# A change to a kernel

A Trainium2 kernel in raw Bass. Each change is traced through the code before it is run; then its result is given, and at the end why.

## The inputs

From the reference program:

~~~python
kernel_name = 'mk_gnn_resnorm_d1_gnn_r8_35aaa1'
_drawn_inputs = setup_inputs
def setup_inputs(seed: int=0):
    np.random.seed(seed)
    _w = jnp.asarray
    def _rec_inputs():
        import jax
        import jax.numpy as jnp
        _gk = jax.random.key(seed)
        x = -0.0005121 + 1.001 * jax.random.normal(jax.random.fold_in(_gk, 1), (6250, 64), jnp.float32)
        src = jax.random.randint(jax.random.fold_in(_gk, 2), (200000,), 0, 6250, jnp.int32)
        dst = jax.random.randint(jax.random.fold_in(_gk, 3), (200000,), 0, 6250, jnp.int32)
        _o = jnp.argsort(dst, stable=True)
        src = src[_o]
        dst = dst[_o]
        edge_attr_64 = -9.77346e-05 + 0.999888 * jax.random.normal(jax.random.fold_in(_gk, 12), (200000, 64), jnp.float32)
        return (x, src, dst, edge_attr_64)
    x, src, dst, edge_attr_64 = _rec_inputs()
    def _L0_gnn_setup():
        import jax, jax.numpy as jnp
        import numpy as np
        N_NODES = 6250
        N_EDGES = 100000
        D_EDGE = 64
        D_NODE = 64
        D_IN = 2 * D_EDGE + D_NODE
        D_HID = 256
        D_OUT = 64
        key = jax.random.key(seed)
        ks = jax.random.split(key, 6)
        node_feat = jax.random.normal(ks[0], (N_NODES, D_NODE), dtype=jnp.float32)
        edge_feat = jax.random.normal(ks[1], (N_EDGES, D_EDGE), dtype=jnp.float32)
        senders = jax.random.randint(ks[2], (N_EDGES,), 0, N_NODES, dtype=jnp.int32)
        receivers = jax.random.randint(ks[3], (N_EDGES,), 0, N_NODES, dtype=jnp.int32)
        W1 = jax.random.normal(ks[4], (D_IN, D_HID), dtype=jnp.float32) * (1.0 / np.sqrt(D_IN))
        b1 = jnp.zeros((D_HID,), dtype=jnp.float32)
        W2 = jax.random.normal(ks[5], (D_HID, D_OUT), dtype=jnp.float32) * (1.0 / np.sqrt(D_HID))
        b2 = jnp.zeros((D_OUT,), dtype=jnp.float32)
        return {'node_feat': node_feat, 'edge_feat': edge_feat, 'senders': senders, 'receivers': receivers, 'W1': W1, 'b1': b1, 'W2': W2, 'b2': b2}
    _L0_gnn_all = _L0_gnn_setup()
    _L0_gnn_in = {k: v for k, v in _L0_gnn_all.items() if k in ('W1', 'b1', 'W2', 'b2')}
    del _L0_gnn_all
    return {'x': x, 'src': src, 'dst': dst, 'edge_attr_64': edge_attr_64, 'L0_gnn_W1': _L0_gnn_in['W1'], 'L0_gnn_b1': _L0_gnn_in['b1'], 'L0_gnn_W2': _L0_gnn_in['W2'], 'L0_gnn_b2': _L0_gnn_in['b2']}
def setup_inputs(seed=0):
    import zlib
    import numpy as np
    out = dict(_drawn_inputs(seed))
    spreads = {'L0_gnn_b1': (0.0, 0.355), 'L0_gnn_b2': (0.0, 0.281)}
    factors = {}
    for name, (base, spread) in spreads.items():
        noise = np.random.default_rng([zlib.crc32(name.encode()), seed]).standard_normal(out[name].shape)
        drawn = base * np.exp(spread * noise) if base else spread * noise
        out[name] = jnp.asarray(drawn.astype(out[name].dtype))
    for name, factor in factors.items():
        out[name] = (out[name] * factor).astype(out[name].dtype)
    return out
~~~

## The kernel

This version passes the check below. Parts that the changes do not touch are left out, as marked.

~~~python
import struct
from contextlib import ExitStack, contextmanager
import concourse.bass as bass
from concourse import mybir
from concourse.alu_op_type import AluOpType as ALU
N_NODES = 6250
N_EDGES = 200000
D = 64
D_HID = 256
P = 128
EPS = 1e-05
COLS = 16
QUAD = 4
QUADS = COLS // QUAD
CHUNK = P * COLS
N_CHUNKS = -(-N_EDGES // CHUNK)
LAST_EDGES = N_EDGES - (N_CHUNKS - 1) * CHUNK
HALVES = 2
HALF = COLS // HALVES
# ... lines 20 to 24 left out
assert N_CHUNKS % 2 == 0 and LAST_EDGES % QUAD == 0 and PAD <= LAST_EDGES and 0 < LAST_ROWS < P
# ... lines 26 to 29 left out
assert TABLE_ROWS >= N_NODES + P and TABLE_ROWS % P == 0
NT = N_NODES // P
N_TILES = NT + 1
REST = N_NODES - NT * P
GT = 4
assert NT % (2 * GT) == 0
# ... lines 36 to 41 stand in the diff
GROUP_NODES = 313
SLOT_GROUPS = -(-N_NODES // GROUP_NODES)
NODE_PAIRS = SLOT_GROUPS // 2
PAIR_NODES = 2 * GROUP_NODES
HOMES = (8,) * MINI
SHARED = SLOTS - sum(HOMES)
HOME_AT = [SLOT_GROUPS * sum(HOMES[:k]) for k in range(MINI + 1)]
SHARED_TILE = HOME_AT[MINI] // P
COLUMN_TILES, HOME_FIRST, SHARED_FIRST, USED_FROM, USED = [], [], [], [], []
for k in range(MINI):
# ... lines 52 to 55 left out
    shared_ahead = (P * len(together) + own + HOMES[k] * SLOT_GROUPS - others, together + home, others, P * len(together) + own, others)
    width, tiles, start, own_at, shared_at = homes_ahead if own + HOMES[k] * SLOT_GROUPS > P * len(home) else min(homes_ahead, shared_ahead)
# ... lines 58 to 63 left out
COLUMN_FROM = [sum(COLUMN_SLOTS[:k]) for k in range(MINI + 1)]
WIDEST = max(USED)
TILE_COLUMNS = [[(k, tiles.index(t)) for k, tiles in enumerate(COLUMN_TILES) if t in tiles] for t in range(NODE_PAIRS)]
HOT_ROW = 106
HOT = -(-GROUP_NODES // HOT_ROW) * HOT_ROW
SUMS = 14
SHARE_CHUNKS = N_CHUNKS - FIRST - SUMS
SHARE_PAIRS = SHARE_CHUNKS // 2
TILES = SHARE_CHUNKS * MINIS
ALL_TILES = NODE_PAIRS * TILES
# ... lines 74 to 77 left out
SUM_FROM = []
# ... lines 79 to 87 left out
assert 2 * SHARED == 4 * HOMES[0] == P // LOADS
PART_TILES = max(b - a for a, b in zip(PART_FROM, PART_FROM[1:]))
SLOT_W = 3 * D + 2
OH_BUFS = 24
ROUND = 4
BY_SCALAR = 1
BY_VECTOR = ROUND - BY_SCALAR
APARTS = 2
BATCHES_OF_RANKS = 2
BATCH_CHUNKS = SHARE_CHUNKS // BATCHES_OF_RANKS
BATCH_TILES = BATCH_CHUNKS * MINIS
RANKS = SLOT_GROUPS * BATCH_TILES
GROUPS_IN_BANK = 512 // BATCH_TILES
RANK_BANKS = [(a, min(GROUPS_IN_BANK, SLOT_GROUPS - a)) for a in range(0, SLOT_GROUPS, GROUPS_IN_BANK)]
# ... lines 102 to 108 stand in the diff
POW = 60
def build(nc, x, src, dst, edges, w1, b1, w2, b2, consts, out):
    fp32 = mybir.dt.float32
    bf16 = mybir.dt.bfloat16
    i32 = mybir.dt.int32
    i16 = mybir.dt.int16
# ... lines 115 to 118 left out
    slot_tab = nc.dram_tensor("slot_tiles", (NODE_PAIRS, P, TILES * SLOT_W), bf16, kind="Internal").ap()
    in_tab = nc.dram_tensor("in_table", (TABLE_ROWS, D), fp32, kind="Internal").ap()
    with ExitStack() as ctx:
        def sb(name, shape, dt=fp32):
            return ctx.enter_context(nc.sbuf_tensor(name, shape, dt))
        def ps(name, shape):
            return ctx.enter_context(nc.psum_tensor(name, shape, fp32))
        def sem(name):
            return ctx.enter_context(nc.semaphore(name))
# ... lines 128 to 140 left out
        nothing = sb("nothing", [P, 6 * D], bf16)
        ones_bf = sb("ones_bf", [P, P], bf16)
        slot = sb("slot", [P, SHARE_CHUNKS + 1, SHARE])
        share_nodes = sb("share_nodes", [P, SHARE_CHUNKS + 1, SHARE, 2], bf16)
        fullest = sb("fullest", [P, BATCHES_OF_RANKS])
        over = sb("over", [P, BATCHES_OF_RANKS])
        is_wide = sb("is_wide", [P, 1])
        spare_row = sb("spare_row", [P, 1])
        ident_bf = sb("ident_bf", [P, P], bf16)
        ident_h = sb("ident_h", [P, P], fp16)
        ident_64 = sb("ident_64", [P, P], bf16)
        ones = sb("ones", [P, P])
# ... lines 153 to 189 left out
        with ExitStack() as early:
            def sb_early(name, shape, dt=fp32):
                return early.enter_context(nc.sbuf_tensor(name, shape, dt))
            rows_i1 = sb_early("rows_i1", [N_CHUNKS, CHUNK], i32)
            share_code = sb_early("share_code", [P, MINI, TILES], i16)
            node_i = sb_early("node_i", [P, MINI, TILES], i32)
            from_group = sb_early("from_group", [P, MINI, SLOT_GROUPS + 1, BATCH_TILES], bf16)
            in_group = sb_early("in_group", [P, MINI, SLOT_GROUPS, BATCH_TILES], bf16)
            surplus = sb_early("surplus", [P, MINI, SLOT_GROUPS])
            earlier = sb_early("earlier", [P, MINI + 1, SLOT_GROUPS])
            earlier_bf = sb_early("earlier_bf", [P, MINI, SLOT_GROUPS], bf16)
            with ExitStack() as first:
                rows_i = [first.enter_context(nc.sbuf_tensor("rows_i0", [N_CHUNKS, CHUNK], i32)), rows_i1]
# ... lines 203 to 209 stand in the diff
                    "p (k t) -> p k t", t=BATCH_TILES) for j in range(7))
        with ExitStack() as middle:
            def sb_middle(name, shape, dt=fp32):
                return middle.enter_context(nc.sbuf_tensor(name, shape, dt))
            with ExitStack() as sharing:
                to_slot = [sharing.enter_context(nc.sbuf_tensor(f"to_slot{m}", [P, COLUMN_FROM[MINI]], bf16)) for m in range(MINIS)]
                slots_out = [sharing.enter_context(nc.sbuf_tensor(f"slots_out{b}", [P, NODE_PAIRS, MINIS, SLOT_W], bf16))
                             for b in range(2)]
            to_node = sb_middle("to_node", [P, OH_BUFS, HOT], bf16)
# ... lines 219 to 222 left out
            used = (OH_BUFS + APARTS) * HOT // 2 + RING * PART_TILES + 2 * GROUP_NODES + NT // GT * (GT // 2) * P + P
            room_left = MINIS * COLUMN_FROM[MINI] // 2 + NODE_PAIRS * MINIS * SLOT_W - used
# ... lines 225 to 237 left out
        psum = ps("psum", [P, 8, 512])
        bank = [psum[:, n, :] for n in range(8)]
        ps_nodes = bank[0]
        ps_pay = bank[1]
        ps_win = [[bank[2 + b][D * h:D * (h + 1), 0:WINDOW] for h in range(HALVES)] for b in range(2)]
        ps_share = bank[4:8]
        ps_y = bank[2:4]
        ps_back = [bank[2 + b][:, 2 * P:4 * P] for b in range(2)]
        ps_hid = [bank[4 + 2 * b:6 + 2 * b] for b in range(2)]
        ps_groups = [bank[4 + 2 * k:6 + 2 * k] for k in range(2)]
        ps_turned = ps_pay[:, 0:2 * P]
        ps_fold = [bank[n][D:2 * D, 0:GROUP_NODES] for n in (3, 2)]
        s_cst = sem("s_cst")
        s_row = [sem(f"s_row{n}") for n in range(2)]
        s_w = sem("s_w")
        s_x = sem("s_x")
# ... lines 254 to 262 stand in the diff
        s_cleared = sem("s_cleared")
        s_from_group = sem("s_from_group")
        s_in_group = sem("s_in_group")
        s_masked = sem("s_masked")
        s_group = sem("s_group")
        s_placed = sem("s_placed")
# ... lines 269 to 271 left out
        s_pre = sem("s_pre")
# ... lines 273 to 277 left out
        s_rows_code = [sem(f"s_rows_code{n}") for n in range(2)]
        s_rows_rest = sem("s_rows_rest")
        s_over = sem("s_over")
# ... lines 281 to 333 left out
        s_ag = sem("s_ag")
        s_mv = sem("s_mv")
        s_rs = sem("s_rs")
        s_ln = sem("s_ln")
        s_out = sem("s_out")
# ... lines 339 to 348 stand in the diff
        block = ctx.enter_context(nc.Block())
        class Mode:
            def __init__(self, n, cols=COLS, window=False, share=False, sums=False, only=0):
                self.n, self.cols, self.window, self.share, self.sums, self.only = n, cols, window, share, sums, only
                self.quads = [(QUAD * q, min(QUAD, cols - QUAD * q)) for q in range(-(-cols // QUAD))]
        EARLY = Mode(0, window=True)
        SHARING = Mode(0, SHARE_FROM, window=True, share=True)
        SUMMING = Mode(0, window=True, sums=True)
        FINAL = Mode(0, COLS - QUAD, window=True, sums=True)
        BY_DST = Mode(1)
        SHARE_BY_SRC = Mode(0, only=SHARE_FROM)
        END_SHARE = FIRST + SHARE_CHUNKS
        SCATTERED = 16 * ((SHARE_FROM * SHARE_CHUNKS + COLS * (N_CHUNKS - SHARE_CHUNKS) - QUAD) // OUT_TABLES + 1)
        assert END_SHARE % 2 == 0
# ... lines 363 to 370 left out
        def targets_no(c, mode):
            if isinstance(c, int) and c <= END_SHARE:
                return c + 1 + (1 if c > 0 else 0)
            if mode is SHARING:
                return c + 2
            return c + 2 + (c - END_SHARE if mode.sums else SUMS)
        def quad_buf(q, b, mode):
            return b if mode is SHARING else q % 2
        def scatter_turn(c, t, mode):
            return quad_no(c, mode) + t // OUT_TABLES
        def quad_rows(n, q):
            h, js = QUAD * q // HALF, slice(QUAD * q % HALF, QUAD * q % HALF + QUAD)
            return (rows_code[n][:, :].rearrange("c (h j p) -> c h p j", h=HALVES, p=P)[:, h, :, js],
# ... lines 384 to 394 stand in the diff
                    chunk(2 * i + b + FIRST, i + FIRST // 2, b, SHARING, 2 * i + b)
            with e.Fori(0, SHARE_PAIRS - apart) as i:
                pair(i)
            for i in range(apart):
                if between is not None:
                    between(i)
                pair(SHARE_PAIRS - apart + i)
        def is_final(c):
            return isinstance(c, int) and c == N_CHUNKS - 1
        def summing_loop(e, chunk):
            jump = e.mark_branch_hint_location()
            for u in range(SUMS):
                c = END_SHARE + u
                chunk(c, c // 2, c % 2, FINAL if is_final(c) else SUMMING, u)
# ... lines 409 to 415 left out
        ROUNDS = -(-NODE_PAIRS // 2)
# ... lines 417 to 428 left out
        def unit_tiles(u, q):
            lead = 0 if u == 0 else LEAD // 2 if u == SUMS - 1 else LEAD
            first = SUM_FROM[u] + lead * q
# ... lines 432 to 473 left out
        def _(e):
# ... lines 475 to 487 left out
            def load_chunk(d, b, pads=1, at=None):
                first, parts_of = d * CHUNK, ((P, HALF), (P, HALF))
# ... lines 490 to 499 left out
            def load_tiles(g, p, a, z):
# ... lines 501 to 503 left out
                both, shared = 2 * HOMES[0], 2 * SHARED
# ... lines 505 to 512 left out
            def step(c, i, b, mode, at):
                if not (isinstance(c, int) and c + 2 >= N_CHUNKS):
                    e.wait_ge(s_rest, c + 3)
                    load_chunk(c + 2, b, at=at if mode.share else None)
                if mode.share:
                    for a, z in STORES:
                        e.wait_ge(s_slot_ev, CHUNK_ROUNDS * at + ROUNDS * (MINIS - 1) + -(-z // 2) + BANKS)
                        e.dma_start(slot_tab[a:z, :, bass.ds(at * (MINIS * SLOT_W), MINIS * SLOT_W)].rearrange("g p w -> p g w"),
                                    slots_out[b][:, a:z, :, :].rearrange("p g m w -> p g (m w)")).then_inc(s_slot_out[b], 16)
                if mode.sums:
                    for k in range(RING, PARTS * NODE_PAIRS):
                        if SUM_FROM[at] < first_tile(k - RING + 1) <= SUM_FROM[at + 1]:
                            e.wait_ge(s_tile, first_tile(k - RING + 1) + OH_BUFS)
                            load_part(k // PARTS, k % PARTS)
# ... lines 527 to 567 left out
            e.wait_ge(s_pre, PRE_FLAG)
            again = e.value_load(flag_i[0:1, 0:1], min_val=0, max_val=1)
            with if_again(e, "sync", again, jump):
# ... lines 571 to 587 left out
                e.wait_ge(s_rest, 2 * N_CHUNKS + SHARE_CHUNKS + 2)
# ... lines 589 to 591 left out
            def group(g, b):
# ... lines 593 to 597 left out
        def _(e):
# ... lines 599 to 608 left out
            def add_chunk(c, i, b, mode, at):
                e.wait_ge(s_tgt, targets_no(c, mode))
                for t in range(mode.cols):
# ... lines 612 to 616 left out
                    if mode.window:
# ... lines 618 to 621 left out
                        e.indirect_dma_start(out_tab, at, payload[b][:, t, :], None,
                                             element_offset=k * TABLE_ROWS * D, compute_op=ALU.add).then_inc(s_tab[k], 16)
                    else:
                        e.wait_ge(s_in, 16 * (COLS * (c - N_CHUNKS) + t + 1))
                        e.nop(nofuse=True)
                        e.indirect_dma_start(in_tab if mode is BY_DST else out_tab, at, payload[b][:, t, :], None,
                                             compute_op=ALU.add).then_inc(s_in, 16)
# ... lines 629 to 639 left out
            e.wait_ge(s_pre, PRE_FLAG)
            again = e.value_load(flag_i[0:1, 0:1], min_val=0, max_val=1)
            with if_again(e, "gpsimd", again, jump):
# ... lines 643 to 647 left out
                e.wait_ge(s_in, 16 * (COLS * (N_CHUNKS + SHARE_CHUNKS) + 1))
                e.sem_inc(s_ina, 1)
                e.sem_inc(s_agg, 1)
            def group(g, b):
# ... lines 652 to 662 left out
        def _(e):
            e.dma_start(cst[:, :], consts).then_inc(s_cst, 16)
            e.wait_ge(s_pre, 1)
            e.sem_inc(s_ev, 2)
            def code_rows(n, q):
                code, own = quad_rows(n, q)
                e.activation(code, own, ACT.Copy, bias=float(CODE)).then_inc(s_rows_code[n], 1)
# ... lines 670 to 679 left out
            def split_hi(i, c, b):
                e.wait_ge(s_feat[b], 32 * (i + 1))
                e.wait_ge(s_quad, QUADS * c + 1)
# ... lines 683 to 690 left out
            def slots(i, s, b, rounds):
                for r in rounds:
                    if r == 0:
                        e.wait_ge(s_slot_out[b], 16 * len(STORES) * (i + 1 - FIRST // 2))
# ... lines 695 to 700 left out
            def share_columns():
                e.activation(share_code[:, :, :].rearrange("p k (c m) -> p k c m", m=MINIS),
                             cols_f[0][:, FIRST:END_SHARE, SHARE_FROM:COLS].rearrange("p c (m k) -> p k c m", m=MINIS),
                             ACT.Copy, bias=float(CODE)).then_inc(s_share_f, 1)
# ... lines 705 to 720 left out
            def chunk(c, i, b, mode, at, ahead=True):
# ... lines 722 to 724 left out
                ahead = ahead and not is_final(c)
# ... lines 726 to 728 left out
                for q in range(QUADS):
                    if q < len(mode.quads):
                        payload_quad(c, b, mode, q)
                    if q == 1 and mode.sums and turned_at(at) is not None:
                        out_of_transposes(turned_at(at))
                    first_sums = mode.sums and at == 0
                    if first_sums and q == QUADS - 1:
# ... lines 736 to 741 stand in the diff
                        put_sums(before, q - 2, c)
                    if ahead and not first_sums and q == 0:
                        split_mid(c + 1, 1 - b)
            def out_of_transposes(g):
                e.wait_ge(s_xt, g + 1)
# ... lines 747 to 763 left out
            def tiles_to_nodes(u, q):
# ... lines 765 to 769 left out
                for part in range(len(ends) + 1):
                    if part:
                        flush(ends[part - 1] // TILES - 1)
                    mine = [divmod(n, TILES) for n in range(cuts[part], min(cuts[part + 1], ALL_TILES)) if by_scalar(n)]
# ... lines 774 to 778 left out
            def flush(g):
                e.wait_ge(s_tile, tile_no(g, TILES) + OH_BUFS)
# ... lines 781 to 786 left out
            def put_sums(g, h, c):
                e.wait_ge(s_fold, 2 * g + (h + 2))
                both = h if is_last(g) else 0
                e.activation(aggT[D:2 * D, bass.ds(g * PAIR_NODES + GROUP_NODES * h, GROUP_NODES)], ps_fold[(c + both) % 2],
# ... lines 791 to 795 left out
            split_mid(0, 0)
            code_rows(0, 1)
            def places(n):
                for k in range(MINI):
                    for a, (g, w) in enumerate(RANK_BANKS):
# ... lines 801 to 808 stand in the diff
            jump = summing_loop(e, chunk)
            flush(NODE_PAIRS - 1)
            for h in range(2):
                put_sums(NODE_PAIRS - 1, h, N_CHUNKS)
            e.wait_ge(s_pre, PRE_FLAG)
# ... lines 814 to 843 left out
            def group(g, b):
# ... lines 845 to 853 left out
        def _(e):
            steps = [0]
            def step(ins):
                steps[0] += 1
                ins.then_inc(s_pre, 1)
                e.wait_ge(s_pre, steps[0])
            e.memset(zeros[:, :, :], 0.0).then_inc(s_zero, 1)
            e.memset(ones[:, :], 1.0).then_inc(s_one, 1)
            e.memset(minus_half[:, :], -0.5)
            step(e.memset(win_at[:, :, :], 0))
            for s, first in ((s_wadd, 1), (s_rest, 2), (s_quad, QUADS + 1),
                             (s_tile, OH_BUFS), (s_slot, CHUNK_ROUNDS), (s_slot_ev, BANKS), (s_fold, 1), (s_folded, 1), (s_to_node_act, 1),
                             (s_slot_out[0], 16 * len(STORES)), (s_slot_out[1], 16 * len(STORES))):
                e.sem_inc(s, first)
            e.wait_ge(s_cst, 16)
            e.tensor_copy(ident_bf[:, :], ident).then_inc(s_one, 1)
# ... lines 870 to 882 left out
            e.tensor_scalar(spare_row[:, :], part_no, float(SPARE), None, ALU.add).then_inc(s_one, 1)
            def code_rows(q):
                code, own = quad_rows(0, q)
                e.tensor_scalar(code, own, CODE, None, ALU.add).then_inc(s_rows_rest, 1)
# ... lines 887 to 897 left out
            code_rows(2)
            e.wait_ge(s_te, BATCHES)
            e.wait_ge(s_one, 6)
            step(e.tensor_scalar(cols_code[0][:, :, :], cols_f[0][:, :, :], float(CODE), None, ALU.add))
            e.wait_ge(s_b, 1)
            lows = HALVES * N_CHUNKS
            step(e.tensor_copy(base[:, :, :].rearrange("p h c -> p (h c)"), bank[7][:, 0:lows]))
            step(e.tensor_copy(win_at[:, 1:, :].rearrange("p c h -> p h c"),
                               bank[7][0:1, 0:lows].rearrange("p (h c) -> p h c", h=HALVES)))
            step(e.tensor_reduce(is_wide[:, :], bank[7][:, lows:lows + HALVES], AX.X, ALU.max))
            step(e.tensor_scalar(is_wide[:, :], is_wide[:, :], 0.5, None, ALU.is_gt))
            step(e.tensor_scalar(shift[:, :], is_wide[:, :], float(1 << 14), None, ALU.mult))
            assert steps[0] == PRE_EARLY, steps
            def relative_to_window(h):
                cols = slice(HALF * h, HALF * (h + 1))
# ... lines 913 to 918 stand in the diff
                    from_code, = struct.unpack("<f", struct.pack("<I", CODE + g * GROUP_NODES << 16))
                    last = e.tensor_scalar(from_group[:, :, g, :], share_code[:, :, tiles].bitcast(bf16), from_code, None, ALU.is_ge)
                return last
            def ranks_ahead(c, q):
                if (c, q) == (0, 1):
# ... lines 924 to 949 stand in the diff
                for k in range(1, MINI):
                    step(e.tensor_tensor(earlier[0:BATCH_TILES, k + 1, :], earlier[0:BATCH_TILES, k, :], surplus[0:BATCH_TILES, k, :],
                                         ALU.add))
                e.tensor_reduce(fullest[0:BATCH_TILES, n:n + 1], earlier[0:BATCH_TILES, MINI, :], AX.X, ALU.max)
                step(e.tensor_copy(earlier_bf[0:BATCH_TILES, 1:MINI, :], earlier[0:BATCH_TILES, 1:MINI, :]))
                assert steps[0] == PRE_EARLIER[n], (n, steps)
            def mask_ranks(n):
# ... lines 957 to 978 stand in the diff
                step(last)
                for k in range(MINI):
                    last = e.scalar_tensor_tensor(by_chunk[:, k, :, :], at_home[:, k, :].rearrange("p (c m) -> p c m", m=MINIS),
                                                  float(HOME_FIRST[k] - HOMES[k]),
                                                  past_home[:, k, :].rearrange("p (c m) -> p c m", m=MINIS), ALU.add, ALU.add)
# ... lines 984 to 1005 stand in the diff
                e.wait_ge(s_over, 1)
                step(e.tensor_reduce(shift[:, :], ps_over, AX.X, ALU.max))
                step(e.tensor_scalar(shift[:, :], shift[:, :], 0.5, None, ALU.is_gt))
            def flags():
                step(e.tensor_tensor(shift[:, :], shift[:, :], is_wide[:, :], ALU.max))
                step(e.tensor_copy(flag_i[:, :], shift[:, :]))
                assert steps[0] == PRE_FLAG, steps
                step(e.tensor_scalar(shift[:, :], shift[:, :], float(1 << 24), None, ALU.mult))
                step(e.tensor_scalar(pair_first, pair_first, shift[:, 0:1], None, ALU.add))
            def split_rest(c, b, halves=None):
                at = slice(0, COLS) if halves is None else slice(HALF * halves[0], HALF * halves[0] + HALF)
                if halves is None or halves == (0,):
# ... lines 1018 to 1020 left out
                last = e.tensor_tensor(rest[:, at, :], feat[b][:, at, :], parts[b][:, at, 1:1 + D], ALU.subtract)
# ... lines 1022 to 1036 left out
            def add_window(c, b, ats, h):
                if h == 0:
                    e.wait_ge(s_quad, QUADS * c + 5)
                e.wait_ge(s_wadd, HALVES * c + h + 2)
                at = ats[h]
                e.tensor_tensor(aggT[0:D, bass.ds(at, WINDOW)], aggT[0:D, bass.ds(at, WINDOW)],
                                ps_win[1 - b][h], ALU.add).then_inc(s_wadd, 1)
# ... lines 1044 to 1049 left out
            def to_slots(s, m, columns):
                for k in columns:
                    if k == 0:
                        e.wait_ge(s_slot, CHUNK_ROUNDS * s + ROUNDS * (m + 1))
                        e.nop(nofuse=True)
                    at = COLUMN_FROM[k] + USED_FROM[k]
                    last = e.tensor_scalar(to_slot[m][:, at:at + USED[k]], iota_h[:, 0:USED[k]],
                                           slot[:, bass.ds(s, 1), MINI * m + k:MINI * m + k + 1].rearrange("p a k -> p (a k)"),
                                           None, ALU.is_equal)
                if MINI - 1 in columns:
                    last.then_inc(s_to_slot, 1)
            def relative(g, p):
# ... lines 1062 to 1064 left out
                e.scalar_tensor_tensor(slot_rel[ring_buf(g, p)][:, 0:n], slots_in[ring_buf(g, p)][:, 0:n, 3 * D],
                                       pair_first[:, bass.ds(g, 1)], slots_in[ring_buf(g, p)][:, 0:n, 3 * D + 1],
                                       ALU.subtract, ALU.add).then_inc(s_slot_rel, 1)
            def tiles_to_nodes(tiles):
                for g, i in (divmod(n, TILES) for n in tiles):
                    p = part_of(i)
                    if (g, i) == (0, 0):
                        e.wait_ge(s_slot, CHUNK_ROUNDS * (SHARE_CHUNKS + 1))
# ... lines 1073 to 1089 left out
            def targets(c, b, d, mode, columns=None):
                first, n = columns or (mode.only, mode.cols)
                e.wait_ge(s_ev, quad_no(c, mode) + n // QUAD + 2)
                e.wait_ge(s_free, c + 1)
                ins = e.scalar_tensor_tensor(target[b][:, first:n], again_sign[b][:, first:n], spare_row[:, 0:1],
# ... lines 1095 to 1110 left out
            def first_summing_chunk(c, b):
# ... lines 1112 to 1114 left out
                e.wait_ge(s_quad, QUADS * c + 1)
# ... lines 1116 to 1129 left out
            def summing_chunk(c, i, b, mode, u):
# ... lines 1131 to 1137 left out
                e.wait_ge(s_quad, QUADS * c + 1)
# ... lines 1139 to 1160 left out
            def sharing_chunk(c, i, b, mode, s):
                no_more = isinstance(s, int) and s == SHARE_CHUNKS - 1
                ats = windows(c)
                e.wait_ge(s_quad, QUADS * c + 1)
# ... lines 1165 to 1176 left out
            def chunk(c, i, b, mode, at, d=None, ahead=True):
# ... lines 1178 to 1184 left out
                if mode.window:
                    ats = ahead_windows.pop() if ahead_windows else windows(c)
                    e.wait_ge(s_quad, QUADS * c + 1)
                for q in range(QUADS):
# ... lines 1189 to 1202 left out
                    if mode is EARLY:
                        ranks_ahead(c, q)
                targets(c, b, d, mode, (QUAD, COLS) if targets_apart(c) else None)
                if mode is EARLY:
                    ranks_ahead(c, QUADS)
            def prologue(c):
                split_rest(c, 0)
                split_lo(c, 0)
            ahead_windows = []
            split_rest(0, 0)
            ahead_windows.append(windows(0))
            e.wait_ge(s_te, 2 * BATCHES)
# ... lines 1215 to 1228 stand in the diff
            for h in range(HALVES):
                add_window(N_CHUNKS, 0, ats, h)
            again = e.value_load(flag_i[0:1, 0:1], min_val=0, max_val=1)
            with if_again(e, "vector", again, jump):
                e.tensor_scalar(cols_code[1][:, :, :], cols_f[1][:, :, :], float(CODE), None, ALU.add).then_inc(s_codes, 1)
# ... lines 1234 to 1249 left out
                with e.Fori(0, N_TILES) as i:
                    e.wait_ge(s_inT, i + 1)
                    cols = aggT[0:D, bass.ds(i * P, P)]
                    e.scalar_tensor_tensor(cols, bank[0][0:D, 0:P], is_wide[0:D, 0:1], cols, ALU.mult, ALU.add).then_inc(s_ina, 1)
# ... lines 1254 to 1257 left out
            def sum_tables(g, b):
                n = tiles_in(g)
                e.wait_ge(s_load[b], 16 * OUT_TABLES * (g // 2 + 1))
                e.tensor_tensor(tabs[b][:, 0:2, 0:n * D], tabs[b][:, 0:2, 0:n * D], tabs[b][:, 2:4, 0:n * D],
                                ALU.add).then_inc(s_half, 1)
# ... lines 1263 to 1265 left out
                e.tensor_tensor(tab_sum[b][:, 0:n * D], tabs[b][:, 0, 0:n * D], tabs[b][:, 1, 0:n * D],
                                ALU.add).then_inc(s_sum, 1)
# ... lines 1268 to 1278 left out
            def group(g, b):
# ... lines 1280 to 1283 left out
                if g < GROUPS:
                    back = ps_back[b][:, 0:2 * P].rearrange("p (t h d) -> p h t d", h=2, d=D)
                    mine, own = (v.rearrange("p (h t) d -> p h t d", h=2) for v in (y[b], tile_cols(xs, g, n)))
                    e.tensor_tensor(mine, own, back, ALU.add).then_inc(s_y, 1)
                else:
                    e.tensor_tensor(y[b][:, 0:1, :], tile_cols(xs, g, n),
                                    ps_back[b][:, 0:D].rearrange("p (t d) -> p t d", d=D), ALU.add).then_inc(s_y, 1)
# ... lines 1291 to 1299 left out
                e.tensor_scalar(var_eps[:, 0:n], mv[:, 0:n, 1], EPS, None, ALU.add).then_inc(s_ag, 1)
# ... lines 1301 to 1318 left out
        def _(e):
            for w, (n, a, z) in enumerate(TBATCH):
# ... lines 1321 to 1326 left out
                for j in range(a, z):
                    last = e.transpose(bank[w % 4][:, (j - a) * N_CHUNKS:(j - a + 1) * N_CHUNKS],
                                       rows_f[n][:, j // HALF * HALF_EDGES + j % HALF:(j // HALF + 1) * HALF_EDGES:HALF], ident[0:N_CHUNKS, 0:N_CHUNKS])
                last.then_inc(s_tp, 1)
            e.wait_ge(s_one, 6)
            e.wait_ge(s_pre, PRE_WIDE)
            lows = HALVES * N_CHUNKS
            e.matmul(bank[7][:, 0:lows], ones[0:N_CHUNKS, :], diag[:, :, :].rearrange("p h c -> p (h c)"), start=True, stop=True)
            e.matmul(bank[7][:, lows:lows + HALVES], ones[0:N_CHUNKS, :], wide[:, :], start=True, stop=True).then_inc(s_b, 1)
# ... lines 1336 to 1348 stand in the diff
                            e.wait_ge(s_first, turn - len(RANK_BANKS) + 1)
                        for j in range(w):
                            to = ps_ranks[a][:, BATCH_TILES * j:BATCH_TILES * (j + 1)]
                            last = e.matmul(to, above_bf[:, :], in_group[:, k, g + j, :], start=True, stop=(k == 0))
                            if k > 0:
# ... lines 1354 to 1370 stand in the diff
                e.nop(nofuse=True)
                for j in range(HALF):
                    for k in range(3):
                        for h in range(HALVES):
                            t = HALF * h + j
                            last = e.matmul(ps_win[b][h], parts[b][:, t, 1 + k * D:1 + (k + 1) * D], onehot[b][:, t // 2, :, t % 2],
                                            start=(j == 0 and k == 0), stop=(j == HALF - 1 and k == 2))
                last.then_inc(s_quad, QUADS)
            def spread(d, q, n):
                row = ident_bf[0:N_CHUNKS, bass.ds(d, 1)].to_broadcast([N_CHUNKS, P])
                e.matmul(ps_nodes[:, :], row, rows_code[n][:, QUAD * P * q:QUAD * P * (q + 1)].bitcast(bf16),
                         start=True, stop=True).then_inc(s_nodes, 1)
            def slot_round(s, b, r):
                m, first = r // ROUNDS, 2 * (r % ROUNDS)
# ... lines 1385 to 1387 left out
                if first == 0:
                    e.wait_ge(s_to_slot, MINIS * s + m + 1)
                for g in range(first, min(first + 2, NODE_PAIRS)):
                    o = g % 2 * SLOT_W
                    columns = TILE_COLUMNS[g]
# ... lines 1393 to 1397 left out
            def sum_tiles(g, i):
                if (g, i) == (0, 0):
                    e.wait_ge(s_slot_ev, CHUNK_ROUNDS * SHARE_CHUNKS + BANKS)
                if i == 0 and g >= 2:
                    e.wait_ge(s_flush, g - 1)
                both = (i, i + 1)
# ... lines 1404 to 1422 left out
            def fold(g, h, c):
# ... lines 1424 to 1426 left out
                both = h if is_last(g) else 0
                e.wait_ge(s_folded, 2 * g + (h + 1) - both)
# ... lines 1429 to 1440 left out
            def payload_quad(c, b, d, mode, q, at=None):
                t0, n = mode.quads[q]
                e.wait_ge(s_same, quad_no(c, mode) + q + 1)
                if mode is EARLY and c == 0 and q == 0:
                    e.wait_ge(s_rows_code[0], 2)
# ... lines 1446 to 1475 left out
            def sharing_chunks():
# ... lines 1477 to 1482 left out
                sharing_tail(SHARE_CHUNKS - 2, 0)
                sharing_head(SHARE_CHUNKS - 1, 1)
                sharing_tail(SHARE_CHUNKS - 1, 1)
            def chunk(c, i, b, mode, at, d=None):
                d = c if d is None else d
                before = sums_before(mode, at)
                if not mode.window:
                    spread(d, 0, mode.n)
                e.wait_ge(s_lo, c + 1)
# ... lines 1492 to 1498 stand in the diff
                    if mode.window:
                        if q == QUADS - 1:
                            if mode.sums and sums_before(mode, at - 1) is not None:
                                e.wait_ge(s_folded, 2 * sums_before(mode, at - 1) + 3)
                            sum_windows(c, b)
                        if mode.sums:
                            for n in unit_tiles(at, q)[::2]:
                                if q == 1 and turned_at(at) is not None and n == unit_tiles(at, q)[LEAD // 4 * 2 - 2]:
                                    x_turned(turned_at(at), quad_no(c, mode) + q + 3)
                                sum_tiles(*divmod(n, TILES))
                    else:
                        e.drain().then_inc(s_quad, 1)
            e.matmul(bank[3][:, 0:WINDOW], nothing[:, 0:P], nothing[:, 0:WINDOW], start=True, stop=True)
            e.wait_ge(s_rows_code[0], 1)
# ... lines 1513 to 1541 left out
            with if_again(e, "tensor", again, jump):
                e.wait_ge(s_codes, 1)
                e.wait_ge(s_rows_code[1], QUADS)
# ... lines 1545 to 1550 left out
                with e.Fori(0, N_TILES) as i:
# ... lines 1552 to 1554 left out
                    e.transpose(bank[0][0:D, 0:P], in_now[:, :], ident).then_inc(s_inT, 1)
# ... lines 1556 to 1590 left out
            def group(g, b):
# ... lines 1592 to 1630 left out
~~~

## The check

Each version is built for the chip and then run in the instruction-level simulator with its race detector on. The run must end, and the outputs must be finite and agree with the reference within bounds. A version can fail by a data race, a semaphore race, a deadlock, NaN or inf, wrong values, a read of memory that it has not written, or a refusal by the build. The simulator fills memory that was never written with NaN and refuses most reads of bytes that still belong to an earlier tile.

## Change 1, to the kernel above

~~~diff
--- before.py
+++ after.py
@@ -36,6 +36,9 @@
 FIRST = 4
 MINIS = 2
 MINI = 6
+RANKS_AFTER = (1, 2)
+FROM_AT = {(0, 1): (1, 5), (0, 2): (5, 9), (0, 3): (9, 13), (1, 1): (13, 17), (1, 2): (17, 20),
+           (2, 0): (1, 6), (2, 1): (6, 11), (2, 2): (11, 16), (2, 3): (16, 20)}
 SHARE = MINIS * MINI
 SHARE_FROM = COLS - SHARE
 SLOTS = P // 2
@@ -102,7 +105,7 @@
 assert SLOT_GROUPS % 2 == 0 and SHARE_CHUNKS % BATCHES_OF_RANKS == 0 and SLOT_GROUPS * SLOTS == NODE_PAIRS * P
 assert len(RANK_BANKS) == 4 and GROUPS_IN_BANK * BATCH_TILES <= 512 and MINI * BATCH_TILES <= 512 and BATCH_TILES <= P
 assert HOT <= WIDEST and HOT % HOT_ROW == 0 and max(HOMES) <= SLOTS and len(set(HOMES)) == 1
-assert FIRST == 2 * BATCHES_OF_RANKS and SHARE_CHUNKS % 2 == 0 and OH_BUFS % ROUND == 0 and TILES % 2 == 0
+assert FIRST == 2 * BATCHES_OF_RANKS and SLOT_GROUPS == 20 and SHARE_CHUNKS % 2 == 0 and OH_BUFS % ROUND == 0 and TILES % 2 == 0
 assert NODE_PAIRS % 2 == 0 and SLOT_GROUPS * GROUP_NODES <= TABLE_ROWS
 assert SHARE_FROM == QUAD == OUT_TABLES and COLS % OUT_TABLES == 0
 CODE = 0x3000
@@ -203,7 +206,8 @@
                 rows_f = [first.enter_context(nc.sbuf_tensor(f"rows_f{n}", [N_CHUNKS, CHUNK], fp32)) for n in range(2)]
             place_flat = sb_early("place", [P, MINI, RANKS], fp16)
             place = place_flat[:, :, :].rearrange("p k (g t) -> p k g t", t=BATCH_TILES)
-            node_hi_i = place_flat[:, :, 0:2 * TILES].bitcast(i32)
+            node_hi_i = slot[:, BATCH_CHUNKS:SHARE_CHUNKS, :].rearrange("p c k -> p (c k)").bitcast(i32).rearrange(
+                "p (k t) -> p k t", t=TILES)
             words = place_flat[:, :, :].rearrange("p k r -> p (k r)")
             both_i, rank_i, taken_i, beyond, at_home, shared, past_home = (
                 words[:, 2 * MINI * BATCH_TILES * j:2 * MINI * BATCH_TILES * (j + 1)].bitcast(i32 if j < 3 else fp32).rearrange(
@@ -254,9 +258,10 @@
         s_xz = sem("s_xz")
         s_share_f = sem("s_share_f")
         ps_ranks = [psum[:, 4 + a, 0:w * BATCH_TILES] for a, (_, w) in enumerate(RANK_BANKS)]
-        ps_found = bank[2][:, 0:MINI * BATCH_TILES]
+        ps_found = [bank[2 + n][:, 0:MINI * BATCH_TILES] for n in range(BATCHES_OF_RANKS)]
         ps_group = bank[0][:, 0:MINI * BATCH_TILES]
-        ps_counts = bank[3][0:BATCH_TILES, P:P + 2 * MINI * SLOT_GROUPS].rearrange("p (k g w) -> p k g w", g=SLOT_GROUPS, w=2)
+        ps_counts = [bank[3 - n][0:BATCH_TILES, P:P + 2 * MINI * SLOT_GROUPS].rearrange("p (k g w) -> p k g w", g=SLOT_GROUPS, w=2)
+                     for n in range(BATCHES_OF_RANKS)]
         ps_over = bank[3][:, 510:512]
         s_counts = sem("s_counts")
         s_first = sem("s_first")
@@ -339,10 +344,10 @@
         PRE_WIDE = 6
         PRE_EARLY = 12
         PRE_GROUPS = (15, 32)
-        PRE_EARLIER = (26, 42)
+        PRE_EARLIER = (23, 40)
         PRE_SLOTS = (31, 48)
-        PRE_NODES = 34
-        PRE_OVER = 43
+        PRE_NODES = 43
+        PRE_OVER = 41
         PRE_FLAG = 52
         W_LOADS = 7
         ROW_LOADS = 5
@@ -384,11 +389,9 @@
                     rows_i[n][:, :].rearrange("c (h p j) -> c h p j", h=HALVES, p=P)[:, h, :, js])
         def early_chunks(chunk, between=None):
             for c in range(FIRST):
-                if c % 2 == 0 and c > 0 and between is not None:
-                    between(c // 2 - 1)
                 chunk(c, c // 2, c % 2, EARLY, None)
-            if between is not None:
-                between(FIRST // 2 - 1)
+                if between is not None and c in RANKS_AFTER:
+                    between(RANKS_AFTER.index(c))
         def sharing_loop(e, chunk, apart=0, between=None):
             def pair(i):
                 for b in range(2):
@@ -736,6 +739,8 @@
                         split_mid(c + 1, 1 - b)
                     if mode is EARLY and (c, q) == (0, 0):
                         share_columns()
+                    if mode is EARLY and c == 1:
+                        code_rows(1, q)
                     if mode.sums:
                         tiles_to_nodes(at, q)
                     if before is not None and q >= 2:
@@ -801,8 +806,6 @@
                         e.wait_ge(s_ranks, len(RANK_BANKS) * (MINI * n + k) + a + 1)
                         e.activation(place[:, k, g:g + w, :].rearrange("p g t -> p (g t)"), ps_ranks[a], ACT.Copy).then_inc(s_first, 1)
             early_chunks(chunk, places)
-            for q in range(QUADS):
-                code_rows(1, q)
             e.wait_ge(s_pre, PRE_NODES)
             put_nodes(0, 0)
             sharing_loop(e, chunk)
@@ -913,6 +916,7 @@
                 step(e.scalar_tensor_tensor(rel[:, :, cols], cols_f[1][:, :, cols], shift[:, 0:1],
                                             base[:, h, :].rearrange("p (c k) -> p c k", k=1).to_broadcast(
                                                 [P, N_CHUNKS, HALF]), ALU.add, ALU.subtract))
+            EARLY_COLUMNS = (2, 0)
             def in_groups(n, groups):
                 tiles = slice(BATCH_TILES * n, BATCH_TILES * (n + 1))
                 for g in groups:
@@ -924,26 +928,40 @@
                     e.wait_ge(s_share_f, 1)
                     e.memset(from_group[:, :, 0, :], 1.0)
                     e.memset(from_group[:, :, SLOT_GROUPS, :], 0.0)
-                if (c, q) == (2, 1):
+                if (c, q) == (2, 0):
                     e.wait_ge(s_group, 1)
-                at = 1 + 4 * (3 * (c % 2) + q - 1)
-                if q in (1, 2, 3) and at < SLOT_GROUPS:
-                    last = in_groups(c // 2, range(at, min(at + 4, SLOT_GROUPS)))
-                    if at + 4 >= SLOT_GROUPS:
+                if (c, q) in FROM_AT:
+                    first, end = FROM_AT[c, q]
+                    last = in_groups(c // 2, range(first, end))
+                    if end == SLOT_GROUPS:
                         last.then_inc(s_from_group, 1)
+                if (c, q) == (1, QUADS - 1):
+                    group_columns(0, range(0, EARLY_COLUMNS[0]))
+            def group_columns(n, columns):
+                if 0 in columns:
+                    e.wait_ge(s_from_group, n + 1)
+                for k in columns:
+                    last = e.tensor_tensor(in_group[:, k, :, :], from_group[:, k, 0:SLOT_GROUPS, :], from_group[:, k, 1:, :],
+                                           ALU.subtract)
+                    if k < MINI - 1:
+                        last.then_inc(s_in_group, 1)
+                        e.wait_ge(s_in_group, (MINI - 1) * n + k + 1)
+                    else:
+                        step(last)
             def nodes_of(n):
                 if n == 0:
                     step(e.tensor_scalar(node_i[:, :, :], share_code[:, :, :], CODE, None, ALU.subtract))
-                step(e.tensor_scalar(node_hi_i[:, :, :], node_i[:, :, :], 0x1F80, None, ALU.bitwise_and))
+                mine = slice(MINI // 2 * n, MINI // 2 * (n + 1))
+                step(e.tensor_scalar(node_hi_i, node_i[:, mine, :], 0x1F80, None, ALU.bitwise_and))
                 by_chunk = share_nodes[:, 0:SHARE_CHUNKS, :, :].rearrange("p c (m k) w -> p k c m w", m=MINIS)
-                high, both = (v[:, :, :].rearrange("p k (c m) -> p k c m", m=MINIS) for v in (node_hi_i, node_i))
-                for k in range(MINI // 2 * n, MINI // 2 * (n + 1)):
-                    e.tensor_copy(by_chunk[:, k, :, :, 0], high[:, k, :, :])
-                    last = e.tensor_tensor(by_chunk[:, k, :, :, 1], both[:, k, :, :], high[:, k, :, :], ALU.subtract)
+                high, both = (v.rearrange("p k (c m) -> p k c m", m=MINIS) for v in (node_hi_i, node_i[:, mine, :]))
+                for j, k in enumerate(range(mine.start, mine.stop)):
+                    e.tensor_copy(by_chunk[:, k, :, :, 0], high[:, j, :, :])
+                    last = e.tensor_tensor(by_chunk[:, k, :, :, 1], both[:, j, :, :], high[:, j, :, :], ALU.subtract)
                 step(last)
             def surplus_of(n):
                 e.wait_ge(s_counts, n + 1)
-                last = e.tensor_scalar(surplus[0:BATCH_TILES, :, :], ps_counts[:, :, :, 0], float(HOMES[0]), 0.0,
+                last = e.tensor_scalar(surplus[0:BATCH_TILES, :, :], ps_counts[n][:, :, :, 0], float(HOMES[0]), 0.0,
                                        ALU.subtract, ALU.max)
                 step(last)
                 step(e.tensor_copy(earlier[0:BATCH_TILES, 1, :], surplus[0:BATCH_TILES, 0, :]))
@@ -957,22 +975,25 @@
                 for k in range(MINI):
                     e.wait_ge(s_first, len(RANK_BANKS) * (MINI * n + k + 1))
                     e.tensor_tensor(place[:, k, :, :], place[:, k, :, :], in_group[:, k, :, :], ALU.mult).then_inc(s_masked, 1)
+                    if n == BATCHES_OF_RANKS - 1 and k in (2, MINI - 1):
+                        clear_slots(k // (MINI // 2))
+            def clear_slots(m):
+                if m == 0:
+                    e.wait_ge(s_rows_code[1], QUADS)
+                    e.wait_ge(s_group, BATCHES_OF_RANKS)
+                e.memset(to_slot[m][:, :], 0.0).then_inc(s_cleared, 1)
             def slots_of(n):
                 e.wait_ge(s_group, n + 1)
                 e.wait_ge(s_placed, n + 1)
-                flat = [v.rearrange("p k t -> p (k t)") for v in (both_i, rank_i, taken_i)]
-                group = ps_group.rearrange("p (k t) -> p k t", t=BATCH_TILES)
+                flat = [v.rearrange("p k t -> p (k t)") for v in (both_i, rank_i, taken_i, beyond, at_home, shared)]
+                h = HOMES[0]
                 by_chunk = slot[:, BATCH_CHUNKS * n:BATCH_CHUNKS * (n + 1), :].rearrange("p c (m k) -> p k c m", m=MINIS)
-                step(e.tensor_copy(flat[0], ps_found))
+                step(e.tensor_copy(flat[0], ps_found[n]))
                 e.tensor_scalar(flat[1], flat[0], SLOTS - 1, None, ALU.bitwise_and)
                 step(e.tensor_scalar(flat[2], flat[0], SLOTS.bit_length() - 1, None, ALU.arith_shift_right))
-                for k in range(MINI):
-                    h = HOMES[k]
-                    e.tensor_scalar(beyond[:, k, :], rank_i[:, k, :], h - 0.5, None, ALU.is_gt)
-                    e.scalar_tensor_tensor(at_home[:, k, :], group[:, k, :], float(h), rank_i[:, k, :], ALU.mult, ALU.add)
-                    last = e.scalar_tensor_tensor(shared[:, k, :], group[:, k, :], float(SHARED - h), taken_i[:, k, :],
-                                                  ALU.mult, ALU.add)
-                step(last)
+                e.tensor_scalar(flat[3], flat[1], h - 0.5, None, ALU.is_gt)
+                e.scalar_tensor_tensor(flat[4], ps_group, float(h), flat[1], ALU.mult, ALU.add)
+                step(e.scalar_tensor_tensor(flat[5], ps_group, float(SHARED - h), flat[2], ALU.mult, ALU.add))
                 for k in range(MINI):
                     last = e.scalar_tensor_tensor(past_home[:, k, :], shared[:, k, :],
                                                   float(SHARED_FIRST[k] - HOME_FIRST[k] - SHARED), beyond[:, k, :], ALU.add, ALU.mult)
@@ -984,22 +1005,15 @@
                 step(last)
                 assert steps[0] == PRE_SLOTS[n], (n, steps)
             def ranks(n):
-                e.wait_ge(s_from_group, n + 1)
-                for k in range(MINI):
-                    last = e.tensor_tensor(in_group[:, k, :, :], from_group[:, k, 0:SLOT_GROUPS, :], from_group[:, k, 1:, :],
-                                           ALU.subtract)
-                    if k < MINI - 1:
-                        last.then_inc(s_in_group, 1)
-                        e.wait_ge(s_in_group, (MINI - 1) * n + k + 1)
-                step(last)
+                group_columns(n, range(EARLY_COLUMNS[n], MINI))
                 assert steps[0] == PRE_GROUPS[n], (n, steps)
-                nodes_of(n)
-                if n == 1:
-                    assert steps[0] == PRE_NODES, steps
                 surplus_of(n)
-                if n == 1:
+                if n == BATCHES_OF_RANKS - 1:
                     step(e.tensor_scalar(over[0:BATCH_TILES, :], fullest[0:BATCH_TILES, :], SHARED + 0.5, None, ALU.is_gt))
                     assert steps[0] == PRE_OVER, steps
+                nodes_of(n)
+                if n == BATCHES_OF_RANKS - 1:
+                    assert steps[0] == PRE_NODES, steps
                 mask_ranks(n)
                 slots_of(n)
             def flag_seen():
@@ -1215,14 +1229,10 @@
             relative_to_window(0)
             split_lo(0, 0)
             early_chunks(chunk, ranks)
+            e.wait_ge(s_cleared, MINIS)
+            to_slots(0, 0, range(MINI))
             e.memset(xs[96:P, NT, :], 0.0).then_inc(s_xz, 1)
             flag_seen()
-            e.wait_ge(s_rows_code[1], QUADS)
-            for m in range(MINIS):
-                last = e.memset(to_slot[m][:, :], 0.0)
-            last.then_inc(s_cleared, 1)
-            e.wait_ge(s_cleared, 1)
-            to_slots(0, 0, range(MINI))
             sharing_loop(e, chunk, apart=1)
             jump = summing_loop(e, chunk)
             ats = windows(N_CHUNKS)
@@ -1336,13 +1346,21 @@
             e.wait_ge(s_te, 2 * BATCHES)
             e.wait_ge(s_pre, PRE_EARLY)
             def ranks(n):
-                e.wait_ge(s_pre, PRE_GROUPS[n])
+                e.wait_ge(s_from_group, n + 1)
+                for g in range(SLOT_GROUPS):
+                    last = e.matmul(ps_group, ident_bf[:, :], from_group[:, :, g, :], start=(g == 0), stop=(g == SLOT_GROUPS - 1))
+                last.then_inc(s_group, 1)
                 for k in range(MINI):
+                    if k < MINI - 1:
+                        e.wait_ge(s_in_group, (MINI - 1) * n + k + 1)
+                    else:
+                        e.wait_ge(s_pre, PRE_GROUPS[n])
                     for g in range(SLOT_GROUPS):
-                        last = e.matmul(ps_counts[:, k, g, :], in_group[:, k, g, :], ones_bf[:, 0:2], start=True, stop=True)
+                        last = e.matmul(ps_counts[n][:, k, g, :], in_group[:, k, g, :], ones_bf[:, 0:2], start=True, stop=True)
                 last.then_inc(s_counts, 1)
-                e.wait_ge(s_pre, PRE_EARLIER[n])
                 for k in range(MINI):
+                    if k == 1:
+                        e.wait_ge(s_pre, PRE_EARLIER[n])
                     for a, (g, w) in enumerate(RANK_BANKS):
                         turn = len(RANK_BANKS) * (MINI * n + k) + a
                         if turn >= len(RANK_BANKS):
@@ -1354,17 +1372,17 @@
                                 last = e.matmul(to, earlier_bf[0:BATCH_TILES, k, g + j:g + j + 1].to_broadcast([BATCH_TILES, P]),
                                                 ident_64[0:BATCH_TILES, 0:BATCH_TILES], start=False, stop=True)
                         last.then_inc(s_ranks, 1)
-                for g in range(SLOT_GROUPS):
-                    last = e.matmul(ps_group, ident_bf[:, :], from_group[:, :, g, :], start=(g == 0), stop=(g == SLOT_GROUPS - 1))
-                last.then_inc(s_group, 1)
-                e.wait_ge(s_masked, MINI * (n + 1))
-                for g in range(SLOT_GROUPS):
-                    last = e.matmul(ps_found, ident_h[:, :], place[:, :, g, :], start=(g == 0), stop=(g == SLOT_GROUPS - 1))
+                for z in range(2):
+                    some = slice(MINI // 2 * z, MINI // 2 * (z + 1))
+                    e.wait_ge(s_masked, MINI * n + MINI // 2 * (z + 1))
+                    for g in range(SLOT_GROUPS):
+                        last = e.matmul(ps_found[n][:, BATCH_TILES * some.start:BATCH_TILES * some.stop], ident_h[:, :],
+                                        place[:, some, g, :], start=(g == 0), stop=(g == SLOT_GROUPS - 1))
                 last.then_inc(s_placed, 1)
                 e.wait_ge(s_pre, PRE_SLOTS[n])
                 if n == BATCHES_OF_RANKS - 1:
                     e.matmul(ps_over, ones[0:BATCH_TILES, :], over[0:BATCH_TILES, :], start=True, stop=True).then_inc(s_over, 1)
-                spread(FIRST // BATCHES_OF_RANKS * (n + 1), 0, 0)
+                spread(RANKS_AFTER[n] + 1, 0, 0)
             def sum_windows(c, b):
                 e.wait_ge(s_hot, c + 1)
                 e.wait_ge(s_wadd, HALVES * c + 2)
@@ -1492,7 +1510,7 @@
                 for q in range(QUADS):
                     if q < len(mode.quads):
                         payload_quad(c, b, d, mode, q, at)
-                    if mode.window and not is_final(c) and not (mode is EARLY and c % 2 == 1) and q == QUADS - 1:
+                    if mode.window and not is_final(c) and not (mode is EARLY and c in RANKS_AFTER) and q == QUADS - 1:
                         spread(c + 1, 0, mode.n)
                     if before is not None and q >= 2:
                         fold(before, q - 2, c)
~~~

### Trace

1. The diff, in order.
 - Constants: `RANKS_AFTER`, `FROM_AT`, a `SLOT_GROUPS == 20` assert.
 - `node_hi_i` moves from `place` into the upper half of `slot`.
 - `ps_found` becomes bank 2 then bank 3; `ps_counts` becomes bank 3 then bank 2. `ps_over` stays in bank 3.
 - `PRE_*` counts change.
 - `early_chunks` calls `between` after chunks 1 and 2, instead of 1 and 3.
 - ScalarE: `code_rows(1, q)` moves into chunk 1.
 - VectorE: `ranks_ahead`, `group_columns`, `nodes_of`, `surplus_of`, `clear_slots`, flattened `slots_of`, new order in `ranks`, `to_slots(0, 0, ...)` before `flag_seen()`.
 - TensorE: `ps_group` first, waits per column, `ps_found` in two halves, `spread(RANKS_AFTER[n] + 1)`, a new skip condition.

2. Sizes. `N_CHUNKS` = 98, `SHARE_CHUNKS` = 98-4-14 = 80, `BATCH_CHUNKS` = 40, `BATCH_TILES` = 80, `TILES` = 160. The slot slice has 40 x 12 = 480 words = 3 x 160, and `mine` covers 3 columns, so the shapes agree. `slot[40:80]` gets its real values in `slots_of(1)`, after `nodes_of(1)` has read the scratch on the same engine and stepped. This closes.

3. Do the step counts hold? `PRE_EARLY` is 12, two window steps give 14, and the last column gives 15. `surplus_of` has 1+1+5+1 = 8 steps, so 23. `nodes_of(0)` adds 3, so 26; `slots_of` adds 5, so 31. Batch 1: 32, 40, over 41, nodes 43, slots 48, then two in `flag_seen` and two in `flags` give 52. Every assert agrees.

4. `FROM_AT`: batch 0 covers 1-4, 5-8, 9-12, 13-16, 17-19 and increments `s_from_group` at (1, 2). Batch 1 covers 1-5, 6-10, 11-15, 16-19 and increments at (2, 3). `group_columns(0, range(0, 2))` at (1, 3) waits for 1. `s_in_group` reaches 5 after batch 0 and 10 after batch 1; TensorE waits for 1..5 and 6..10. The overwrite of `from_group` in chunk 2 follows `s_group >= 1`. All met.

5. Does the ranks work without the `PRE_EARLIER` wait at k = 0 read anything unwritten? `if k > 0` guards `earlier_bf`, and the wait stands at k = 1. Banks 4 to 7 are guarded from turn 4 on by `s_first`. For batch 1, `place` must not be overwritten while `both_i` and its neighbours, which alias it, are in use: `places(1)` waits on `s_ranks`, TensorE on columns that VectorE makes only after `slots_of(0)` has stepped. Ordered.

6. Bank 0: `ps_group` is written after `payload_quad` q = 3 waited on `s_same`; the next `spread` waits for `PRE_SLOTS[n]`. Spreads: chunk 0 makes 1, ranks(0) makes 2, ranks(1) makes 3, chunk 3 makes 4. None is missed or doubled.

7. Found halves: z = 1 starts with `start=True` in the same bank and clears written-bits of the finished z = 0 group. The Trainium skill's PSUM page says only bits are cleared, not data, and nothing accumulates onto z = 0 again. Closed.

8. Clearing early: `to_slot` is allocated where the early tensors lay. `clear_slots(0)` waits for `s_rows_code[1] >= QUADS` (`rows_i1` read) and `s_group >= 2` (`from_group` read by TensorE). `share_code` and `node_i` are finished with on VectorE by `nodes_of(1)`. ScalarE's `code_rows(1, q)` in chunk 1 needs `rows_i1` loaded; TensorE waited for `s_te` at `2 * BATCHES` before chunk 0, and ScalarE's evacuations of chunk 0 follow TensorE. `s_cleared` gets two increments and a wait for `MINIS` = 2. No fault in the printed lines; the placement of `rows_code[1]` is left out.

9. Banks 2 and 3 against windows. `ps_win[b]` lies in bank 2 + b; chunk c sums into bank 2 + c % 2, and VectorE's `add_window` in chunk c reads bank 2 + (1 - b), the window of chunk c-1.
 - ranks(0): counts in bank 3 from column 128 up beside window 1; found in bank 2, whose window 0 was added in VectorE's chunk 1, before its `mask_ranks(0)`.
 - ranks(1): counts in bank 2 beside window 2; found in bank 3, whose window 1 was added in VectorE's chunk 2. TensorE waits on VectorE for both.

 These hold, with the window taken to end at column 128, as the passing `ps_counts` needs.

10. `ps_over = bank[3][:, 510:512]` is left. TensorE writes it at the end of ranks(1). Formerly that followed chunk 3, so the next TensorE write to bank 3 was chunk 5's window. Now ranks(1) precedes chunk 3, and chunk 3 has b = 1, so `sum_windows(3, 1)` writes bank 3, partitions 0-127. VectorE reads `ps_over` in `flag_seen()`, which still stands after `early_chunks`. Question: is that read ordered against `sum_windows(3)`?

11. The read waits for `s_over >= 1`, met back in ranks(1), before chunk 3. `sum_windows(j)` brings `s_quad` to 5 + 4(j+1): 17 after j = 2, 21 after j = 3. VectorE's chunk 3 waits for `QUADS * c + 1` = 13 and, in `add_window`, `QUADS * c + 5` = 17. Neither shows `sum_windows(3)`.
 - `targets(3)` waits on `s_ev`, at most the evacuation of the last payload quad, which TensorE computes before `sum_windows(3)`.
 - Then come `s_cleared >= 2` (own memsets), `to_slots(0, 0, ...)` with `s_slot` 10 (pre-set to `CHUNK_ROUNDS`), and an `xs` memset. None waits for TensorE.

12. The other direction: does `sum_windows(3)` wait for `flag_seen`? It waits for `s_hot >= 4` and `s_wadd >= 8`, both fed by work in VectorE's chunk 3 or earlier. The first sum of 21 on `s_quad` that VectorE demands is `add_window` of chunk 4, after `flag_seen`. So no order exists.

13. Do they meet in time? `sum_windows` is 8 x 3 x 2 = 48 matmuls issued after payload quad 3 and one `spread`; VectorE gets from that quad's evacuation to the reduce through targets, six `tensor_scalar` ops, a memset. Both are a few microseconds. The bytes are disjoint (columns 510-511 against 0 to `WINDOW`), but the Trainium skill's PSUM page says a TensorE write and a VectorE access to one bank and quadrant collide even at disjoint columns, and the chip does not arbitrate.

14. Weighing. Counts, aliases and semaphore targets hold. The one open place is the VectorE read of `ps_over` in bank 3, now unordered with TensorE's chunk 3 window in the same bank. The values would likely survive, so the expected first failure is a report of a PSUM bank conflict. Whether it is raised depends on the detector treating an unordered same-bank pair, or their actual overlap, as a race; hidden lines of the vector chunk could also hold a wait.

Verdict before the run: it fails with a data race (chance of passing: 35 in 100).

### Result

The version failed with a data race.

~~~text
PsumBankConflict: PSUM bank conflict (core 0): DVE READ(psum) and the earlier PE WRITE(psum) both use PSUM bank 3, partitions 0-31, and nothing orders them: the earlier instruction is PE instruction #1236 and engine DVE is only synchronized with PE instructions through #1188.
Prior Instruction I-13462 :  PE Matmult out=[dt.float32@psum_set+1536:[[4096, 64], [1, 48]]] in=[dt.bfloat16@onehot1_set+289:[[1024, 128], [2, 48]], dt.bfloat16@parts1_set+1494:[[3120, 128], [1, 64]]] start_tensor_calc=False stop_tensor_calc=True tile_size=(128, 64) tile_position=(0, 0) 
Current Instruction I-7317 : DVE TensorReduce wait:S[s_over]>=1 out=[dt.float32@shift_set:[[1, 128], [1, 1]]] in=[dt.float32@psum_set+2046:[[4096, 128], [1, 2]]] op=AluOpType.max axis=AxisListType.X  update:S[s_pre]++1
~~~

## Trying a fix

Steps 10 to 12 found this fault. DVE `TensorReduce` I-7317 reads `ps_over`, bank 3, behind `s_over` alone; PE `Matmult` I-13462, #1236, writes the chunk 3 window there. DVE knows PE only through #1188. The reduce must precede the work that releases `sum_windows(3)`.

~~~diff
--- before.py
+++ after.py
@@ -1017,4 +1017,6 @@
                 mask_ranks(n)
                 slots_of(n)
+                if n == BATCHES_OF_RANKS - 1:
+                    flag_seen()
             def flag_seen():
                 e.wait_ge(s_over, 1)
@@ -1233,5 +1235,4 @@
             to_slots(0, 0, range(MINI))
             e.memset(xs[96:P, NT, :], 0.0).then_inc(s_xz, 1)
-            flag_seen()
             sharing_loop(e, chunk, apart=1)
             jump = summing_loop(e, chunk)
~~~

The reduce now completes, through its step wait, before VectorE enters chunk 3, whose likely `s_hot` increment releases `sum_windows(3)`. TensorE raises `s_over` after step 48 without needing chunk 3, so no deadlock arises. Steps 49 and 50 keep their numbers, leaving 51 and 52 for `flags`. The risk is a left-out line of chunk 3 that still uses `shift`, or a later fault hidden by this stop; both look less likely than a pass. Chance of passing: 82 in 100.

The patched version passed the check.

The run confirms that moving `flag_seen()` orders the read before chunk 3's window, and that the step totals hold; the patched version was not run on a chip. This cures the fault. It gives up VectorE entering chunk 3 while TensorE still computes `ps_over`. The forecast's link through `s_hot` guessed at the left-out lines that raise it. Issuing the `ps_over` matmul earlier, after `PRE_OVER`, would not mend the fault by itself, since the read would still have to be ordered against chunk 3's window.

## Why change 1 failed

The deciding rule, from the Trainium skill's PSUM page: two engines in one bank and quadrant need an order even at disjoint columns. The page measures a TensorE write against a VectorE read as `PSUM_COLLISION` with wrong data, so a chip would be harmed whenever the two overlap in time; that overlap is not run. Before the change, `ranks(1)` followed chunk 3, and bank 3's next window, chunk 5's, needed VectorE work that came after `flag_seen()`.

The trace in hindsight. The forecast of the trace was right, and steps 10 to 12 decided it. Recounted: `s_quad` reaches 5 + 4·4 = 21 against 13 and 17; `sum_windows` issues 48 matmuls, of which the message names the 47th (`h` = 0 with stop set); the step totals 23, 31, 40, 43, 48 and 52 all agree.

Step 8 rested on left-out lines for `rows_code[1]`, step 9 assumed the window's width, and step 13 estimated the timing without a run. Step 14's guess that the values "would likely survive" is weaker than the PSUM page, where colliding readers mostly get wrong data. The result settles step 14's doubt: no hidden wait ordered the pair, and the detector objects to a missing order. The patched version passed with the read moved ahead of chunk 3 and `ps_over` left in bank 3, so the place of the read was enough to mend.

To carry over. When a stage is moved ahead of another chunk, check every PSUM read that stayed behind: each TensorE write to the same bank and quadrant must be ordered either before the read or after it, whatever the columns.
